# A change to a kernel

A Trainium2 kernel in Tile for eight cores. Each change is traced through the code before it is run; then its result is given, and at the end why.

## The inputs

From the reference program:

~~~python
kernel_name = 'mk_flamingo_gated_d1_seqx_r8_45d129'
~~~

The reference program's inputs, by name, type and shape, before any split over the cores:

~~~text
x: bfloat16 [2, 256, 256]
ctx_512: bfloat16 [2, 512, 64]
g_xattn: bfloat16 [1]
g_ffn: bfloat16 [1]
L0_xattn_Wq: bfloat16 [2048, 256]
L0_xattn_w_kc_q: bfloat16 [16, 128, 192]
L0_xattn_w_kc_kv: bfloat16 [16, 128, 64]
L0_xattn_W_qr: bfloat16 [16, 192, 64]
L0_xattn_W_kr: bfloat16 [16, 64, 64]
L0_xattn_Wo: bfloat16 [256, 2048]
L0_ffn_gate_w: bfloat16 [64, 256]
L0_ffn_gu_w: bfloat16 [64, 128, 256]
L0_ffn_dp_w: bfloat16 [64, 256, 64]
L0_ffn_sh_gate_w: bfloat16 [64, 256]
L0_ffn_sh_up_w: bfloat16 [64, 256]
L0_ffn_sh_down_w: bfloat16 [256, 64]
L0_ffn_sh_gate1_w: bfloat16 [1, 256]
~~~

## The kernel

This version passes the check below.

~~~python
import numpy as np
from concourse import mybir
from concourse.masks import make_identity
AF = mybir.ActivationFunctionType
ALU = mybir.AluOpType
AX = mybir.AxisListType
BF = mybir.dt.bfloat16
F32 = mybir.dt.float32
ALL = ("core_a", "core_b", "hbm")
def input_shard_spec():
    return {
        "x": ("core_a", ("core_b", "hbm"), None),
        "ctx_512": ("core_a", None, None),
        "L0_xattn_Wq": (ALL, None),
        "L0_xattn_w_kc_q": (ALL, None, None),
        "L0_xattn_w_kc_kv": (ALL, None, None),
        "L0_xattn_W_qr": (ALL, None, None),
        "L0_xattn_W_kr": (ALL, None, None),
        "L0_xattn_Wo": (None, ALL),
        "L0_ffn_gu_w": (ALL, None, None),
        "L0_ffn_dp_w": (ALL, None, None),
    }
def rope_table():
    d = np.arange(0, 64, 2, dtype=np.float32)
    inv = 1.0 / 10000.0 ** (d / 64)
    t = np.arange(512, dtype=np.float32)
    fr = t[:, None] * inv[None, :].astype(np.float32)
    sin, cos = np.sin(fr), np.cos(fr)
    sin[:, :16] *= -1.0
    tab = np.stack([cos.reshape(128, 4, 32), sin.reshape(128, 4, 32)], axis=1)
    return np.ascontiguousarray(tab.astype(np.float32)).reshape(128, 256)
ENG = mybir.EngineType
def kernel(tc, ins, outs):
    nc = tc.nc
    tab_d = nc.inline_tensor(rope_table(), name="rope_tab")
    with tc.sbuf_pool(name="sb", bufs=1) as sb, tc.psum_pool(name="ps", bufs=1) as ps:
        with tc.manual_schedule(engines={ENG.PE, ENG.DVE, ENG.Activation, ENG.Pool, ENG.SP}):
            body(tc, nc, ins, outs[0], tab_d, sb, ps)
def body(tc, nc, ins, out, tab_d, sb, ps):
    V, A, G, T = nc.vector, nc.scalar, nc.gpsimd, nc.tensor
    mm = T.matmul
    def S(shape, dt, name):
        return sb.tile(shape, dt, name=name)
    cnt = [0]
    def P(bank, shape=(128, 512), dt=F32):
        cnt[0] += 1
        return ps.tile(list(shape), dt, tag=f"b{bank}", bufs=1, name=f"p{bank}_{cnt[0]}")
    x_own = S([64, 260], BF, "x_own")
    ctx = S([128, 4, 64], BF, "ctx")
    tab = S([128, 2, 4, 32], F32, "tab")
    wq = S([128, 2, 256], BF, "wq")
    wkq = S([128, 2, 192], BF, "wkq")
    wkv = S([128, 2, 64], BF, "wkv")
    wqr = S([96, 2, 2, 64], BF, "wqr")
    wkr = S([64, 2, 64], BF, "wkr")
    wo = S([128, 2, 256], BF, "wo")
    s1 = S([128, 256], BF, "s1")
    s2 = S([65, 256], BF, "s2")
    shd = S([128, 2, 64], BF, "shd")
    guw = S([128, 8, 256], BF, "guw")
    dpw = S([128, 2, 8, 64], BF, "dpw")
    gx = S([128, 2], BF, "gx")
    D1, D2 = nc.sync.dma_start, nc.scalar.dma_start
    A.preload_act_table_set("natural_log_exp_and_others")
    D1(out=x_own[:, 0:256], in_=ins["x"][0])
    D2(out=wqr[:], in_=ins["L0_xattn_W_qr"][:].rearrange("h (c p) r -> p h c r", c=2))
    D1(out=wkr[:], in_=ins["L0_xattn_W_kr"][:].rearrange("h d r -> d h r"))
    D2(out=wkq[:], in_=ins["L0_xattn_w_kc_q"][:].rearrange("h k q -> k h q"))
    D1(out=wq[:], in_=ins["L0_xattn_Wq"][:].rearrange("(h k) d -> k h d", h=2))
    D2(out=ctx[:], in_=ins["ctx_512"][0].rearrange("(p j) d -> p j d", j=4))
    D1(out=tab[:].rearrange("p a j d -> p (a j d)"), in_=tab_d[:])
    D1(out=wo[:], in_=ins["L0_xattn_Wo"][:].rearrange("(c n) k -> n c k", c=2))
    D1(out=gx[:, 0:1], in_=ins["g_xattn"][:].unsqueeze(0).to_broadcast([128, 1]))
    D1(out=gx[:, 1:2], in_=ins["g_ffn"][:].unsqueeze(0).to_broadcast([128, 1]))
    for k in range(2):
        D1(out=guw[:, 4 * k:4 * k + 4], in_=ins["L0_ffn_gu_w"][4 * k:4 * k + 4].rearrange("e i d -> i e d"))
    D1(out=wkv[:], in_=ins["L0_xattn_w_kc_kv"][:].rearrange("h k d -> k h d"))
    D1(out=s1[0:64, :], in_=ins["L0_ffn_gate_w"][:])
    D1(out=s1[64:128, :], in_=ins["L0_ffn_sh_gate_w"][:])
    D1(out=s2[0:64, :], in_=ins["L0_ffn_sh_up_w"][:])
    D1(out=s2[64:65, :], in_=ins["L0_ffn_sh_gate1_w"][:])
    D1(out=shd[:], in_=ins["L0_ffn_sh_down_w"][:].rearrange("(c p) i -> p c i", c=2))
    for c in range(2):
        D1(out=dpw[:, c], in_=ins["L0_ffn_dp_w"][:, 128 * c:128 * c + 128, :].rearrange("e p i -> p e i"))
    ident = S([128, 128], BF, "ident")
    ident2 = S([128, 64], BF, "ident2")
    ones = S([128, 128], BF, "ones")
    sel = S([128, 4, 128], BF, "sel")
    selt = S([128, 3, 128], BF, "selt")
    perm = S([64, 128], BF, "perm")
    i16 = S([128, 16], BF, "i16")
    eps = S([128, 1], F32, "eps")
    wtr = S([128, 8, 64], BF, "wtr")
    q0 = S([128, 8, 64], BF, "q0")
    q1 = S([128, 8, 64], BF, "q1")
    ka0 = S([128, 4, 128], BF, "ka0")
    ka1 = S([128, 4, 128], BF, "ka1")
    kv = S([128, 4, 132], BF, "kv")
    dum = S([128, 512], BF, "dum")
    xnT_all = S([128, 8, 2, 64], BF, "xnT_all")
    o_all = S([128, 8, 260], BF, "o_all")
    xn1T_all = S([128, 8, 2, 64], BF, "xn1T_all")
    rec = S([128, 4, 256], BF, "rec")
    fin_all = [S([48, 8, 256], BF, "fin_all0"), S([16, 8, 256], BF, "fin_all1")]
    V.memset(dum[:], 0.0)
    V.memset(eps[:], 1e-5)
    V.memset(x_own[:, 256:260], 0.0)
    make_identity(nc, ident[:])
    def dummy(n, cols=512, bank=7):
        pd = P(bank)
        for _ in range(n):
            mm(pd[:, 0:cols], dum[:, 0:128], dum[:, 0:cols], start=True, stop=True)
    with tc.collective(
        replica_groups=[list(range(8))],
        shared_outs=[xnT_all[:], o_all[:], xn1T_all[:], rec[:], fin_all[0][:], fin_all[1][:], q0[0:64], q1[64:128], wtr[0:8]],
        sems=10,
    ) as cc:
        sems = cc.sems
        bc = cc.remote_dma_broadcast_einops
        G.memset(ka0[64:128], 1.0)
        G.memset(ka1[0:64], 1.0)
        G.memset(kv[:, :, 128:129], 1.0)
        G.memset(ones[:], 1.0 / 256)
        G.memset(wtr[:], 0.0)
        dummy(7)
        st = S([64, 6], F32, "st")
        ag = S([64, 2], F32, "ag")
        lv = S([64, 2], F32, "lv")
        V.bn_stats(st[:], x_own[:, 0:256])
        V.bn_aggr(ag[:], st[:])
        A.activation(lv[:, 0:1], ag[:, 1:2], AF.Ln, bias=eps[0:64])
        A.activation(lv[:, 1:2], lv[:, 0:1], AF.Exp, scale=-0.5)
        xc = S([64, 256], BF, "xc")
        V.tensor_scalar(xc[:], x_own[:, 0:256], ag[:, 0:1], None, op0=ALU.subtract)
        dg = S([64, 64], BF, "dg")
        V.tensor_scalar(dg[:], ident[0:64, 0:64], lv[:, 1:2], None, op0=ALU.mult)
        wT = S([64, 512], BF, "wT")
        pw = P(2, (64, 512), BF)
        for h in range(2):
            for c in range(2):
                T.transpose(pw[:, 192 * h + 96 * c:192 * h + 96 * c + 96], wqr[:, h, c, :], ident[0:96, 0:96])
        for h in range(2):
            T.transpose(pw[:, 384 + 64 * h:448 + 64 * h], wkr[:, h, :], ident[0:64, 0:64])
        pt = P(6, (128, 2, 64))
        for c in range(2):
            mm(pt[:, c], xc[:, 128 * c:128 * c + 128], dg[:], start=True, stop=True)
        xT = S([128, 2, 64], BF, "xT")
        A.copy(wT[:], pw[:])
        V.tensor_copy(xT[:], pt[:])
        bc(xnT_all[:], xT[:], remote_sem=sems[0], repeat="R p c t -> S p R c t")
        r1 = S([128, 4, 64], F32, "r1")
        r2 = S([128, 4, 64], F32, "r2")
        def pairs(ap):
            return ap.rearrange("p j (a b) -> p j a b", b=2)
        def dup(ap, n):
            return ap.unsqueeze(3).to_broadcast([128, 4, n, 2])
        G.tensor_tensor(pairs(r1[:]), pairs(ctx[:]), dup(tab[:, 0], 32), op=ALU.mult)
        G.tensor_tensor(i16[:], ident[:, 0:16], ident[:, 16:32], op=ALU.add)
        for k in range(2, 8):
            G.tensor_tensor(i16[:], i16[:], ident[:, 16 * k:16 * k + 16], op=ALU.add)
        G.memset(selt[:], 0.0)
        for t in range(3):
            G.tensor_copy(selt[:, t, 16 * t:16 * t + 16], i16[:])
        t1 = S([96, 2, 2, 256], BF, "t1")
        p1 = [P(0, (96, 2, 256)), P(1, (96, 2, 256))]
        for h in range(2):
            for c in range(2):
                mm(p1[h][:, c], wkq[:, h, 96 * c:96 * c + 96], wq[:, h, :], start=True, stop=True)
        p2 = P(3, (96, 2, 2, 64))
        for h in range(2):
            for c in range(2):
                mm(p2[:, h, c], wT[:, 192 * h + 96 * c:192 * h + 96 * c + 96], wT[:, 384 + 64 * h:448 + 64 * h], start=True, stop=True)
        bcw = S([96, 2, 2, 64], BF, "bcw")
        A.copy(t1[:, 0], p1[0][:])
        V.tensor_copy(t1[:, 1], p1[1][:])
        A.copy(bcw[:], p2[:])
        V.tensor_tensor(pairs(r2[:, :, 0:32]), pairs(ctx[:, :, 32:64]), dup(tab[:, 1, :, 0:16], 16), op=ALU.mult)
        V.tensor_tensor(pairs(r2[:, :, 32:64]), pairs(ctx[:, :, 0:32]), dup(tab[:, 1, :, 16:32], 16), op=ALU.mult)
        p3 = [P(4, (128, 2, 64)), P(5, (128, 2, 64))]
        mh = S([128, 2, 128], BF, "mh")
        for c in range(2):
            for h in range(2):
                for k in range(2):
                    mm(p3[c][:, h], t1[:, h, k, 128 * c:128 * c + 128], bcw[:, h, k, :], start=(k == 0), stop=(k == 1))
        A.copy(mh[:, 0].rearrange("p (h k) -> p h k", h=2), p3[0][:])
        V.tensor_copy(mh[:, 1].rearrange("p (h k) -> p h k", h=2), p3[1][:])
        V.tensor_tensor(kv[:, :, 0:64], r1[:], r2[:], op=ALU.add)
        V.tensor_copy(kv[:, :, 64:128], kv[:, :, 0:64])
        cc.wait_inc(sems[0], 16, acquire=[xnT_all[:]])
        pqs = [P(0, (128, 4, 64)), P(1, (128, 4, 64))]
        for k in range(2):
            for c in range(2):
                mm(pqs[k][:], mh[:, c, :], xnT_all[:, 4 * k:4 * k + 4, c, :], start=(c == 0), stop=(c == 1))
        qs = S([128, 8, 64], BF, "qs")
        V.tensor_copy(qs[:, 0:4], pqs[0][:])
        A.copy(qs[:, 4:8], pqs[1][:])
        bc(q0[0:64], qs[0:64], remote_sem=sems[1], rearrange="R p S t -> S p R t")
        bc(q1[64:128], qs[64:128], remote_sem=sems[2], rearrange="R p S t -> S p R t")
        G.tensor_tensor(ident2[:], ident[:, 0:64], ident[:, 64:128], op=ALU.add)
        pkv = P(2, (128, 4, 128), BF)
        for j in range(4):
            T.transpose(pkv[:, j], kv[:, j, 0:128], ident[:])
        V.tensor_copy(ka0[0:64], pkv[0:64])
        A.copy(ka1[64:128], pkv[64:128])
        ga = S([128, 12], F32, "ga")
        tg = S([128, 4], F32, "tg")
        A.activation(ga[:, 0:2], gx[:], AF.Abs)
        A.activation(ga[:, 2:4], ga[:, 0:2], AF.Exp, scale=-2.0)
        A.activation(ga[:, 4:6], gx[:], AF.Sign)
        A.activation(ga[:, 6:8], ga[:, 2:4], AF.Ln, bias=1.0)
        A.activation(ga[:, 8:10], ga[:, 6:8], AF.Exp, scale=-1.0)
        G.tensor_tensor(ga[:, 10:12], ga[:, 2:4], ga[:, 4:6], op=ALU.mult)
        G.tensor_tensor(ga[:, 10:12], ga[:, 4:6], ga[:, 10:12], op=ALU.subtract)
        G.tensor_tensor(tg[:, 0:2], ga[:, 10:12], ga[:, 8:10], op=ALU.mult)
        G.tensor_scalar(tg[:, 2:3], tg[:, 1:2], 0.5, None, op0=ALU.mult)
        po = P(3, (128, 2, 2, 128), BF)
        pm = P(6, (128, 2))
        for h in range(2):
            for c in range(2):
                T.transpose(po[:, h, c], wo[:, c, 128 * h:128 * h + 128], ident[:])
            for c in range(2):
                mm(pm[:, h:h + 1], wo[:, c, 128 * h:128 * h + 128], ones[:, 0:1], start=(c == 0), stop=(c == 1))
        woT = S([128, 2, 260], BF, "woT")
        wom = S([128, 2], F32, "wom")
        V.tensor_copy(wom[:], pm[:])
        V.tensor_copy(woT[:, :, 256:257], wom[:].unsqueeze(2))
        for h in range(2):
            V.tensor_scalar(woT[:, h, 0:256], po[:, h].rearrange("p c n -> p (c n)"), wom[:, h:h + 1], None, op0=ALU.subtract)
        guT = S([128, 4, 2, 2, 128], BF, "guT")
        dT = S([128, 4, 2, 128], BF, "dT")
        ws = S([128, 2, 193], BF, "ws")
        shdT = S([64, 2, 128], BF, "shdT")
        def prep_gu(p, bank, eng):
            pw = P(bank, (128, 2, 2, 128), BF)
            for e in range(2):
                for c in range(2):
                    T.transpose(pw[:, e, c], guw[:, 2 * p + e, 128 * c:128 * c + 128], ident[:])
            if eng is None:
                return pw
            eng(guT[:, p].rearrange("p c g (e i) -> p e (c g) i", e=2), pw[:].rearrange("p e c (g i) -> p e (c g) i", g=2))
        def prep_d(c, bank, eng):
            pw = P(bank, (128, 4, 128), BF)
            for p in range(4):
                T.transpose(pw[:, p], dpw[:, c, 2 * p:2 * p + 2, :].rearrange("p e i -> p (e i)"), ident[:])
            eng(dT[:, :, c, :], pw[:])
        def prep_s(bank):
            pw = P(bank, (128, 1024), BF)
            for c in range(2):
                T.transpose(pw[:, 256 * c:256 * c + 128], s1[:, 128 * c:128 * c + 128], ident[:])
                T.transpose(pw[:, 256 * c + 128:256 * c + 193], s2[:, 128 * c:128 * c + 128], ident[0:65, 0:65])
                T.transpose(pw[0:64, 512 + 128 * c:640 + 128 * c], shd[:, c, :], ident[:])
            return pw
        prep_gu(0, 5, A.copy)
        cc.wait_inc(sems[1], 16, acquire=[q0[0:64]])
        cc.wait_inc(sems[2], 16, acquire=[q1[64:128]])
        nm = S([128, 8], F32, "nm")
        ctxn = S([128, 4, 2, 64], BF, "ctxn")
        ctxT = S([128, 4, 128], BF, "ctxT")
        ex = S([128, 4, 2, 4, 128], BF, "ex")
        def scores(r):
            pa = P(r % 3)
            mm(pa[64:128], q0[0:64, r, :], ka0[0:64].rearrange("p j l -> p (j l)"), start=True, stop=True)
            mm(pa[0:64], q1[64:128, r, :], ka1[64:128].rearrange("p j l -> p (j l)"), start=True, stop=True)
            V.tensor_reduce(nm[:, r:r + 1], pa[:], axis=AX.X, op=ALU.max, negate=True)
        def diag(g):
            rs = slice(2 * g, 2 * g + 2)
            (V if g == 3 else G).tensor_tensor(
                q0[64:128, rs], ident2[64:128].unsqueeze(1).to_broadcast([64, 2, 64]),
                nm[64:128, rs].unsqueeze(2).to_broadcast([64, 2, 64]), op=ALU.mult)
            G.tensor_tensor(q1[0:64, rs], ident2[0:64].unsqueeze(1).to_broadcast([64, 2, 64]),
                            nm[0:64, rs].unsqueeze(2).to_broadcast([64, 2, 64]), op=ALU.mult)
        def expo(g):
            for h, (q, ka) in enumerate(((q0, ka0), (q1, ka1))):
                pb = P(((3, 4), (3, 4), (0, 3), (1, 4))[g][h], (128, 4, 128))
                for j in range(4):
                    mm(pb[:, j], ka[:, j, :], q[:, 2 * g:2 * g + 2, :].rearrange("p r t -> p (r t)"), start=True, stop=True)
                A.activation(ex[:, g, h], pb[:], AF.Exp)
        pcs = {}
        def pv(g):
            pc = P((5, 7, 0, 3)[g], (128, 2, 65))
            pcs[g] = pc
            for h in range(2):
                for j in range(4):
                    mm(pc[:, h], ex[:, g, h, j, :], kv[:, j, 64:129], start=(j == 0), stop=(j == 3))
        def norm(g):
            pc = pcs[g]
            ri = S([128, 2], F32, f"ri{g}")
            V.reciprocal(ri[:], pc[:, :, 64])
            V.tensor_tensor(ctxn[:, g], pc[:, :, 0:64], ri[:].unsqueeze(2).to_broadcast([128, 2, 64]), op=ALU.mult)
        def oproj(gs, bank):
            n = len(gs)
            pct = P(bank, (128, n, 128), BF)
            for i, g in enumerate(gs):
                T.transpose(pct[:, i], ctxn[:, g].rearrange("p h d -> p (h d)"), ident[:])
            V.tensor_copy(ctxT[:, gs[0]:gs[0] + n], pct[:])
        def cols(r):
            return ctxT[:, r // 2, 64 * (r % 2):64 * (r % 2) + 64]
        def oproj2(g):
            for r in (2 * g, 2 * g + 1):
                for c in range(2):
                    mm(pxT[:, c], o_all[:, r, 128 * c:128 * c + 128], cols(r), start=False, stop=(r == 7 and c == 1))
        def resid(g):
            for r in (2 * g, 2 * g + 1):
                mm(px[:], cols(r), o_all[:, r, 0:257], start=False, stop=(r == 7))
        scores(0)
        scores(1)
        po2 = P(4, (128, 257))
        for h in range(2):
            mm(po2[64 * h:64 * h + 64, :], wkv[:, h, :], woT[:, h, 0:257], start=True, stop=True)
        osb = S([128, 260], BF, "osb")
        G.memset(osb[:, 256:260], 0.0)
        A.activation(osb[:, 0:257], po2[:], AF.Copy, scale=tg[:, 0:1])
        bc(o_all[:], osb[:], remote_sem=sems[3], repeat="R p f -> S p R f")
        diag(0)
        scores(2)
        prep_gu(1, 6, A.copy)
        scores(3)
        diag(1)
        scores(4)
        scores(5)
        diag(2)
        expo(0)
        scores(6)
        scores(7)
        diag(3)
        expo(1)
        expo(2)
        pv(0)
        pv(1)
        norm(0)
        norm(1)
        expo(3)
        pxT = P(6, (128, 2, 64))
        for c in range(2):
            mm(pxT[:, c], xc[:, 128 * c:128 * c + 128], ident[0:64, 0:64], start=(c == 0), stop=False)
        pv(2)
        oproj((0, 1), 2)
        norm(2)
        cc.wait_inc(sems[3], 16, acquire=[o_all[:]])
        pv(3)
        norm(3)
        oproj((2,), 1)
        oproj2(0)
        oproj2(1)
        px = P(7, (64, 257))
        mm(px[:], ident[0:64, 0:64], x_own[:, 0:257], start=True, stop=False)
        oproj((3,), 2)
        oproj2(2)
        oproj2(3)
        resid(0)
        resid(1)
        G.memset(perm[:], 0.0)
        G.tensor_copy(perm[:, 0:16], ident[0:64, 48:64])
        G.memset(sel[:], 0.0)
        for p in range(4):
            G.tensor_copy(
                sel[0:8, p, :].rearrange("p (e i) -> p e i", e=2),
                ident[0:8, 2 * p:2 * p + 2].unsqueeze(2).to_broadcast([8, 2, 64]),
            )
        sq = S([128, 2, 64], BF, "sq")
        A.activation(sq[:], pxT[:], AF.Square)
        pvr = P(5, (128, 64))
        for c in range(2):
            mm(pvr[:], ones[:], sq[:, c], start=(c == 0), stop=(c == 1))
        lv2 = S([128, 2, 64], F32, "lv2")
        A.activation(lv2[:, 0], pvr[:], AF.Ln, bias=eps[:])
        A.activation(lv2[:, 1], lv2[:, 0], AF.Exp, scale=-0.5)
        pws = prep_s(1)
        A.copy(ws[:], pws[:, 0:512].rearrange("p (c n) -> p c n", c=2)[:, :, 0:193])
        xn1T = S([128, 2, 64], BF, "xn1T")
        V.tensor_tensor(xn1T[:], pxT[:], lv2[:, 1].unsqueeze(1).to_broadcast([128, 2, 64]), op=ALU.mult)
        bc(xn1T_all[:], xn1T[:], remote_sem=sems[4], repeat="R p c t -> S p R c t")
        prep_gu(2, 3, V.tensor_copy)
        prep_d(0, 0, A.copy)
        pr = P(5, (64, 193))
        for c in range(2):
            mm(pr[:], xn1T[:, c, :], ws[:, c, :], start=(c == 0), stop=(c == 1))
        pw3 = prep_gu(3, 4, None)
        resid(2)
        resid(3)
        t8 = S([64, 8], F32, "t8")
        V.max(t8[:], pr[:, 0:64])
        nmx = S([64, 1], F32, "nmx")
        V.tensor_scalar(nmx[:], t8[:, 0:1], -1.0, None, op0=ALU.mult)
        xm = S([64, 1], F32, "xm")
        V.tensor_copy(xm[:], px[:, 256:257])
        V.tensor_copy(shdT[:].rearrange("p c n -> p (c n)"), pws[0:64, 512:768])
        V.tensor_copy(guT[:, 3].rearrange("p c g (e i) -> p e (c g) i", e=2), pw3[:].rearrange("p e c (g i) -> p e (c g) i", g=2))
        le = S([64, 64], F32, "le")
        A.activation(le[:], pr[:, 0:64], AF.Exp, bias=nmx[:])
        A.preload_act_table_set("silu_and_others")
        wu = S([64, 64], F32, "wu")
        wsum = S([64, 2], F32, "wsum")
        V.scalar_tensor_tensor(wu[:], pr[:, 0:64], t8[:, 7:8], le[:], op0=ALU.is_ge, op1=ALU.mult, accum_out=wsum[:, 0:1])
        V.reciprocal(wsum[:, 1:2], wsum[:, 0:1])
        wn = S([64, 64], BF, "wn")
        V.tensor_scalar(wn[:], wu[:], wsum[:, 1:2], tg[0:64, 1:2], op0=ALU.mult, op1=ALU.mult)
        prep_d(1, 3, V.tensor_copy)
        dummy(1, 512, 0)
        cc.wait_inc(sems[4], 16, acquire=[xn1T_all[:]])
        xv = xn1T_all[:].rearrange("p r c (t i) -> p c t r i", t=4)
        wv = wtr[:].rearrange("p r (t i) -> p t r i", t=4)
        its, iws, sgs, pds, pus, wbs = {}, {}, {}, {}, {}, {}
        part = S([128, 4, 256], BF, "part")
        TS = (slice(0, 3), slice(3, 4))
        NT = (3, 1)
        def flat(ap):
            return ap.rearrange("p t r i -> p (t r i)")
        def gate(f, p):
            pg = P(p % 2, (128, NT[f], 8, 16))
            for c in range(2):
                mm(pg[:], guT[:, p, c, 0, :], xv[:, c, TS[f]], start=(c == 0), stop=(c == 1))
            sgs[f, p] = S([128, 128 * NT[f]], BF, f"sg{f}{p}")
            A.activation(sgs[f, p][:], flat(pg[:]), AF.Silu)
        def up(f, p, mul=True):
            pu = P(2 + p % 2, (128, NT[f], 8, 16))
            for c in range(2):
                mm(pu[:], guT[:, p, c, 1, :], xv[:, c, TS[f]], start=(c == 0), stop=(c == 1))
            pus[f, p] = pu
            if mul:
                upm(f, p)
        def upm(f, p):
            its[f, p] = S([128, 128 * NT[f]], BF, f"it{f}{p}")
            V.tensor_tensor(its[f, p][:], flat(pus[f, p][:]), sgs[f, p][:], op=ALU.mult)
        def wgt(f, p):
            pwb = P(4 + p % 2, (128, NT[f], 8, 16))
            mm(pwb[:], sel[:, p, :], wv[:, TS[f]], start=True, stop=True)
            wbs[f, p] = S([128, 128 * NT[f]], BF, f"wb{f}{p}")
            A.copy(wbs[f, p][:], flat(pwb[:]))
        def iw(f, p):
            iws[f, p] = S([128, 128 * NT[f]], BF, f"iw{f}{p}")
            V.tensor_tensor(iws[f, p][:], its[f, p][:], wbs[f, p][:], op=ALU.mult)
        def down(f, p):
            d = dT[:, p].rearrange("p c n -> p (c n)")
            if f == 0:
                if p == 0:
                    pds[0] = [P(6, (128, 2, 256)), P(7, (128, 256))]
                for t in range(3):
                    o = pds[0][0][:, t] if t < 2 else pds[0][1][:]
                    mm(o, iws[0, p][:, 128 * t:128 * t + 128], d, start=(p == 0 and t != 1), stop=(p == 3 and t != 0))
            else:
                if p == 0:
                    pds[1] = [P(0, (128, 128)), P(5, (128, 128))]
                for k in range(2):
                    mm(pds[1][k][:], iws[1, p], d[:, 128 * k:128 * k + 128], start=(p == 0), stop=(p == 3))
        def send(f):
            if f == 0:
                A.copy(part[:, 0:2], pds[0][0][:])
                V.tensor_copy(part[:, 2], pds[0][1][:])
            else:
                V.tensor_copy(part[:, 3, 0:128], pds[1][0][:])
                A.copy(part[:, 3, 128:256], pds[1][1][:])
            bc(rec[:, TS[f]], part[:, TS[f]], remote_sem=sems[6 + f],
               rearrange="R (S i) t f -> S (R i) t f", sizes={"S": 8})
        pfs = {}
        def base(f):
            if f == 0:
                pfs[0] = [P(1, (128, 256))]
            else:
                pfs[1] = [P(3, (128, 256))]
            n = 256 // len(pfs[f])
            for k, pf in enumerate(pfs[f]):
                cs = slice(n * k, n * k + n)
                mm(pf[:], ident[0:64, :] if f == 0 else perm[:], x1[:, cs], start=True, stop=False)
                mm(pf[:], shiT[:, 48 * f:48 * f + 128], shdT[:].rearrange("p c n -> p (c n)")[:, cs], start=False, stop=False)
        def combine(f):
            cc.wait_inc(sems[6 + f], 16, acquire=[rec[:, TS[f]]])
            n = 256 // len(pfs[f])
            rows = 16 * NT[f]
            fin = S([rows, 256], BF, f"fin{f}")
            for k, pf in enumerate(pfs[f]):
                cs = slice(n * k, n * k + n)
                for t in range(NT[f]):
                    mm(pf[:], selt[:, t, :], rec[:, 3 * f + t, cs], start=False, stop=(t == NT[f] - 1))
            for k, pf in enumerate(pfs[f]):
                cs = slice(n * k, n * k + n)
                A.copy(fin[:, cs], pf[0:rows])
            bc(fin_all[f][:], fin[:], remote_sem=sems[8 + f], repeat="R p f -> S p R f")
        def gate1():
            pg = P(0, (128, 4, 128))
            for p in range(4):
                for c in range(2):
                    mm(pg[:, p].rearrange("p (r i) -> p r i", i=16), guT[:, p, c, 0, :], xn1T_all[:, :, c, 48:64], start=(c == 0), stop=(c == 1))
            sgs[1] = S([128, 4, 128], BF, "sg1")
            A.activation(sgs[1][:], pg[:], AF.Silu)
        def wgt1():
            pwb = P(4, (128, 4, 128))
            for p in range(4):
                mm(pwb[:, p].rearrange("p (r i) -> p r i", i=16), sel[:, p, :], wtr[:, :, 48:64], start=True, stop=True)
            wbs[1] = S([128, 4, 128], BF, "wb1")
            A.copy(wbs[1][:], pwb[:])
        def up1():
            pu = P(2, (128, 4, 128))
            for p in range(4):
                for c in range(2):
                    mm(pu[:, p].rearrange("p (r i) -> p r i", i=16), guT[:, p, c, 1, :], xn1T_all[:, :, c, 48:64], start=(c == 0), stop=(c == 1))
            it = S([128, 4, 128], BF, "it1")
            w = S([128, 4, 128], BF, "iw1")
            for k in range(2):
                V.tensor_tensor(it[:, 2 * k:2 * k + 2], pu[:, 2 * k:2 * k + 2], sgs[1][:, 2 * k:2 * k + 2], op=ALU.mult)
            for k in range(2):
                V.tensor_tensor(w[:, 2 * k:2 * k + 2], it[:, 2 * k:2 * k + 2], wbs[1][:, 2 * k:2 * k + 2], op=ALU.mult)
            for p in range(4):
                iws[1, p] = w[:, p]
        gate(0, 0)
        pwt = P(4, (64, 64), BF)
        T.transpose(pwt[:], wn[:], ident[0:64, 0:64])
        up(0, 0, False)
        wts = S([64, 64], BF, "wts")
        V.tensor_copy(wts[:], pwt[:])
        bc(wtr[0:8], wts[:], remote_sem=sems[5], rearrange="R (S e) t -> S e R t", sizes={"S": 8})
        upm(0, 0)
        x1 = S([64, 256], BF, "x1")
        A.activation(x1[:], px[:, 0:256], AF.Identity, bias=xm[:])
        gate(0, 1)
        up(0, 1)
        shs = S([64, 64], BF, "shs")
        sm = S([64, 2], F32, "sm")
        A.activation(shs[:], pr[:, 64:128], AF.Silu)
        A.activation(sm[:, 0:1], pr[:, 192:193], AF.Tanh, scale=0.5)
        A.activation(sm[:, 1:2], sm[:, 0:1], AF.Identity, bias=tg[0:64, 2:3], scale=tg[0:64, 2:3])
        gate(0, 2)
        up(0, 2)
        cc.wait_inc(sems[5], 16, acquire=[wtr[0:8]])
        wgt(0, 0)
        iw(0, 0)
        shi = S([64, 64], BF, "shi")
        V.scalar_tensor_tensor(shi[:], pr[:, 128:192], sm[:, 1:2], shs[:], op0=ALU.mult, op1=ALU.mult)
        gate(0, 3)
        up(0, 3)
        wgt(0, 1)
        iw(0, 1)
        wgt(0, 2)
        iw(0, 2)
        down(0, 0)
        wgt(0, 3)
        iw(0, 3)
        psi = P(3, (64, 64), BF)
        T.transpose(psi[:], shi[:], ident[0:64, 0:64])
        shiT = S([64, 176], BF, "shiT")
        G.memset(shiT[:, 64:176], 0.0)
        V.tensor_copy(shiT[:, 0:64], psi[:])
        gate1()
        down(0, 1)
        down(0, 2)
        down(0, 3)
        send(0)
        wgt1()
        up1()
        base(0)
        base(1)
        for p in range(4):
            down(1, p)
        send(1)
        combine(0)
        combine(1)
        for f in range(2):
            cc.wait_inc(sems[8 + f], 16, acquire=[fin_all[f][:]])
    ov = out[:, :, :].rearrange("b (r t) d -> t (b r) d", t=64)
    nc.scalar.dma_start(out=ov[0:48], in_=fin_all[0][:])
    nc.sync.dma_start(out=ov[48:64], in_=fin_all[1][:])
~~~

## The check

Each version is built for the chip and then run in the instruction-level simulator with its race detector on. The run must end, and the outputs must be finite and agree with the reference within bounds. A version can fail by a data race, a semaphore race, a deadlock, NaN or inf, wrong values, a read of memory that it has not written, or a refusal by the build. The simulator fills memory that was never written with NaN and refuses most reads of bytes that still belong to an earlier tile. Tile gives a tile its slot at its first write; tiles of one tag take their slots in the order in which the code first writes them, while other ready work may be reordered; a deadlock over slots is found when the kernel is built.

## Change 1, to the kernel above

~~~diff
--- before.py
+++ after.py
@@ -242,13 +242,19 @@
             pw = P(bank, (128, 4, 128), BF)
             for p in range(4):
                 T.transpose(pw[:, p], dpw[:, c, 2 * p:2 * p + 2, :].rearrange("p e i -> p (e i)"), ident[:])
+            if eng is None:
+                return pw
             eng(dT[:, :, c, :], pw[:])
         def prep_s(bank):
-            pw = P(bank, (128, 1024), BF)
+            pw = P(bank, (128, 512), BF)
             for c in range(2):
                 T.transpose(pw[:, 256 * c:256 * c + 128], s1[:, 128 * c:128 * c + 128], ident[:])
                 T.transpose(pw[:, 256 * c + 128:256 * c + 193], s2[:, 128 * c:128 * c + 128], ident[0:65, 0:65])
-                T.transpose(pw[0:64, 512 + 128 * c:640 + 128 * c], shd[:, c, :], ident[:])
+            V.tensor_copy(ws[:], pw[:].rearrange("p (c n) -> p c n", c=2)[:, :, 0:193])
+        def prep_sd(bank):
+            pw = P(bank, (64, 256), BF)
+            for c in range(2):
+                T.transpose(pw[:, 128 * c:128 * c + 128], shd[:, c, :], ident[:])
             return pw
         prep_gu(0, 5, A.copy)
         cc.wait_inc(sems[1], 16, acquire=[q0[0:64]])
@@ -347,8 +353,6 @@
         oproj((3,), 2)
         oproj2(2)
         oproj2(3)
-        resid(0)
-        resid(1)
         G.memset(perm[:], 0.0)
         G.tensor_copy(perm[:, 0:16], ident[0:64, 48:64])
         G.memset(sel[:], 0.0)
@@ -359,32 +363,31 @@
             )
         sq = S([128, 2, 64], BF, "sq")
         A.activation(sq[:], pxT[:], AF.Square)
+        prep_s(1)
         pvr = P(5, (128, 64))
         for c in range(2):
             mm(pvr[:], ones[:], sq[:, c], start=(c == 0), stop=(c == 1))
         lv2 = S([128, 2, 64], F32, "lv2")
         A.activation(lv2[:, 0], pvr[:], AF.Ln, bias=eps[:])
         A.activation(lv2[:, 1], lv2[:, 0], AF.Exp, scale=-0.5)
-        pws = prep_s(1)
-        A.copy(ws[:], pws[:, 0:512].rearrange("p (c n) -> p c n", c=2)[:, :, 0:193])
         xn1T = S([128, 2, 64], BF, "xn1T")
         V.tensor_tensor(xn1T[:], pxT[:], lv2[:, 1].unsqueeze(1).to_broadcast([128, 2, 64]), op=ALU.mult)
         bc(xn1T_all[:], xn1T[:], remote_sem=sems[4], repeat="R p c t -> S p R c t")
         prep_gu(2, 3, V.tensor_copy)
         prep_d(0, 0, A.copy)
+        pws = prep_sd(1)
+        resid(0)
         pr = P(5, (64, 193))
         for c in range(2):
             mm(pr[:], xn1T[:, c, :], ws[:, c, :], start=(c == 0), stop=(c == 1))
         pw3 = prep_gu(3, 4, None)
+        resid(1)
         resid(2)
         resid(3)
         t8 = S([64, 8], F32, "t8")
         V.max(t8[:], pr[:, 0:64])
         nmx = S([64, 1], F32, "nmx")
         V.tensor_scalar(nmx[:], t8[:, 0:1], -1.0, None, op0=ALU.mult)
-        xm = S([64, 1], F32, "xm")
-        V.tensor_copy(xm[:], px[:, 256:257])
-        V.tensor_copy(shdT[:].rearrange("p c n -> p (c n)"), pws[0:64, 512:768])
         V.tensor_copy(guT[:, 3].rearrange("p c g (e i) -> p e (c g) i", e=2), pw3[:].rearrange("p e c (g i) -> p e (c g) i", g=2))
         le = S([64, 64], F32, "le")
         A.activation(le[:], pr[:, 0:64], AF.Exp, bias=nmx[:])
@@ -395,8 +398,8 @@
         V.reciprocal(wsum[:, 1:2], wsum[:, 0:1])
         wn = S([64, 64], BF, "wn")
         V.tensor_scalar(wn[:], wu[:], wsum[:, 1:2], tg[0:64, 1:2], op0=ALU.mult, op1=ALU.mult)
-        prep_d(1, 3, V.tensor_copy)
-        dummy(1, 512, 0)
+        pwd = prep_d(1, 3, None)
+        xm = S([64, 1], F32, "xm")
         cc.wait_inc(sems[4], 16, acquire=[xn1T_all[:]])
         xv = xn1T_all[:].rearrange("p r c (t i) -> p c t r i", t=4)
         wv = wtr[:].rearrange("p r (t i) -> p t r i", t=4)
@@ -509,44 +512,48 @@
         wts = S([64, 64], BF, "wts")
         V.tensor_copy(wts[:], pwt[:])
         bc(wtr[0:8], wts[:], remote_sem=sems[5], rearrange="R (S e) t -> S e R t", sizes={"S": 8})
-        upm(0, 0)
-        x1 = S([64, 256], BF, "x1")
-        A.activation(x1[:], px[:, 0:256], AF.Identity, bias=xm[:])
-        gate(0, 1)
-        up(0, 1)
+        V.tensor_copy(dT[:, :, 1, :], pwd[:])
+        V.tensor_copy(xm[:], px[:, 256:257])
         shs = S([64, 64], BF, "shs")
         sm = S([64, 2], F32, "sm")
+        A.activation(sm[:, 0:1], pr[:, 192:193], AF.Tanh, scale=0.5)
         A.activation(shs[:], pr[:, 64:128], AF.Silu)
-        A.activation(sm[:, 0:1], pr[:, 192:193], AF.Tanh, scale=0.5)
-        A.activation(sm[:, 1:2], sm[:, 0:1], AF.Identity, bias=tg[0:64, 2:3], scale=tg[0:64, 2:3])
-        gate(0, 2)
-        up(0, 2)
+        V.tensor_copy(shdT[:].rearrange("p c n -> p (c n)"), pws[:])
+        G.tensor_scalar(sm[:, 1:2], sm[:, 0:1], 1.0, tg[0:64, 2:3], op0=ALU.add, op1=ALU.mult)
+        upm(0, 0)
+        gate(0, 1)
+        up(0, 1, False)
+        shi = S([64, 64], BF, "shi")
+        V.scalar_tensor_tensor(shi[:], pr[:, 128:192], sm[:, 1:2], shs[:], op0=ALU.mult, op1=ALU.mult)
+        upm(0, 1)
+        x1 = S([64, 256], BF, "x1")
         cc.wait_inc(sems[5], 16, acquire=[wtr[0:8]])
         wgt(0, 0)
         iw(0, 0)
-        shi = S([64, 64], BF, "shi")
-        V.scalar_tensor_tensor(shi[:], pr[:, 128:192], sm[:, 1:2], shs[:], op0=ALU.mult, op1=ALU.mult)
-        gate(0, 3)
-        up(0, 3)
+        gate(0, 2)
+        up(0, 2)
         wgt(0, 1)
         iw(0, 1)
-        wgt(0, 2)
-        iw(0, 2)
-        down(0, 0)
-        wgt(0, 3)
-        iw(0, 3)
         psi = P(3, (64, 64), BF)
         T.transpose(psi[:], shi[:], ident[0:64, 0:64])
         shiT = S([64, 176], BF, "shiT")
         G.memset(shiT[:, 64:176], 0.0)
         V.tensor_copy(shiT[:, 0:64], psi[:])
+        A.activation(x1[:], px[:, 0:256], AF.Identity, bias=xm[:])
+        gate(0, 3)
+        down(0, 0)
+        up(0, 3)
+        wgt(0, 2)
+        iw(0, 2)
+        down(0, 1)
+        wgt(0, 3)
+        iw(0, 3)
         gate1()
-        down(0, 1)
         down(0, 2)
+        wgt1()
+        up1()
         down(0, 3)
         send(0)
-        wgt1()
-        up1()
         base(0)
         base(1)
         for p in range(4):
~~~

### Trace

1. Hunks in order.
 - `prep_d`: `eng is None` now returns the tile.
 - `prep_s`: tile shrinks to (128, 512) BF and its copy to `ws` moves to DVE. New `prep_sd`: a (64, 256) BF tile for the `shd` transposes.
 - `resid(0)`, `resid(1)` leave their place after `oproj2(3)` (bank 7, `px`).
 - `prep_s(1)` moves before `pvr`; `prep_sd(1)` and `resid(0)` come before `pr`, `resid(1)` after `pw3`. The `xm` and `shdT` copies leave.
 - `prep_d(1, 3, None)` becomes `pwd`; the dummy on bank 0 goes.
 - FFN section: DVE copies of `pwd`, `xm`, `pws` come after the `wtr` broadcast; `sm` column 1 moves to Pool; `shi`, `x1`, `psi`, the gates, ups, wgts, downs, `wgt1` and `up1` are reordered.

2. New `prep_s`. Per c the transposes write columns 256c..256c+127 and 256c+128..256c+192; the copy reads 0:193 of each 256, which is exactly those. 512 BF columns are 1 KiB, inside one bank. The 65-wide transpose has an odd count, and the Trainium skill says a 2-byte transpose then zeroes the half-word after the last element. For c=0 that is column 193, which nothing reads. Column 256 is untouched.

3. New `prep_sd`. `shd[:, c, :]` is [128, 64], so its transpose is [64, 128] into `pw[:, 128 * c:128 * c + 128]`. Both c fill 256 columns, and `shdT` flattened is [64, 256]. Shapes agree, and all bytes read are written.

4. Bank 1. Order of tiles: `oproj((2,),1)`, `prep_s`, `prep_sd`, `gate(0,1)`, `gate(0,3)`, `base(0)`. Is each freed before PE blocks on it? The first is freed by the `ctxT` copy. `prep_s` is freed by the DVE `ws` copy, which needs only transposes of `s1` and `s2`. `pws` is freed by `V.tensor_copy(shdT..., pws[:])`, which stands in DVE order after `wts`, the `dT` copy and `xm`. So `wts` must not need a PE instruction that itself waits for bank 1.

5. `wts` reads `pwt`, whose declaration is `pwt = P(4, (64, 64), BF)`: bank 4. The earlier bank 4 tile is `pw3`, read by the `guT[:, 3]` copy, ahead of `wn` on DVE. PE's transpose therefore waits only for `wn`. DVE passes `wts`, `pwd`, `xm`, `pws`; then PE enters `gate(0,1)`. No cycle through bank 1.

6. Bank 3. Tiles: `prep_gu(2,3)`, `pwd`, `up(0,1)`, `psi`, `up(0,3)`, `base(1)`. `pwd` is released by `V.tensor_copy(dT[:, :, 1, :], pwd[:])`, ahead of `up(0,1)`. `up(0,1, False)` leaves its read to `upm(0, 1)`, which DVE meets after `shi`. Does `shi` wait on something behind `psi`? It reads `pr`, `shs` (ACT) and `sm` column 1 (Pool). ACT produces tanh and `shs` directly after the first gate's Silu, so none of this needs later PE work. `psi` is then freed by the `shiT` copy, before `up(0,3)`.

7. Bank 5: `pvr`, `pr`, `wgt(0,1)`, `wgt(0,3)`, `pds[1][1]`. The last reader of `pr` is `shi`, in code before `wgt(0, 1)`. `pvr` is read by Ln before `pr`.

8. Bank 7: `px` stays open until `resid(3)`. Its matmuls run r=0 to 7 after the `start=True` residual, with stop at r=7. Nothing else is written in bank 7 meanwhile, so the zero region is not cleared by another group. Readers: `xm` after `resid(3)`, and `x1` on ACT. `down(0, 0)` allocates bank 7 after the `x1` activation; ACT reaches `x1` after `wb00`, `sg02`, `wb01`, all fed by PE instructions ahead of `down(0, 0)`. Bank 6's `pxT` has its last reader in `xn1T`, long before.

9. Banks 0, 2, 4 by hand.
 - Bank 0: `prep_d(0)` by ACT copy, `gate(0,0)`, `gate(0,2)`, `gate1`, `pds[1][0]`; each release is the Silu preceding the next tile.
 - Bank 2: `up(0,0)` is freed by `upm(0, 0)`, now after `shdT` but before `up(0, 2)`; then `up1` waits for `upm(0,2)`, earlier on DVE.
 - Bank 4: `pwt`, `wgt(0,0)`, `wgt(0,2)`, `wgt1`; ACT copies free them in order.

10. The tail. PE runs `down(0,2)`, `wgt1`, `up1`, `down(0,3)`. `down(0,3)` needs `iw03`, which stands on DVE before `it1`; `up1` needs no result of `down(0,3)`. `send(0)` reads banks 6 and 7 after p=3. Down's p order is still 0,1,2,3, with start and stop flags unaltered. `down(0,0)` reads `dT` c=1 after its DVE copy, a tracked tile dependency.

11. Values. The old gate was tanh·t + t with t = `tg[0:64, 2:3]`; the new one is (tanh + 1)·t with `op0=ALU.add, op1=ALU.mult`, the same number. Operands are SBUF, F32, on Pool, so the ban on Pool in PSUM is respected. `shi` has one PSUM tensor input, `pr`; `shs` is SBUF.

12. Is Pool order a hazard? `sm` waits for ACT tanh, and the `shiT` memset follows. Tanh waits for `pr` and ACT order. Its input is ready before the gate.

13. Semaphores: `sems[5]` still has its broadcast ahead of its wait, and the awaited broadcast depends on `wn` and `pwt` only. Indices and counts of all waits are unaltered. The removed dummy carried no wait; `gate(0,0)` gets its own slot wait on `prep_d(0)`'s ACT copy.

14. Weighing. The riskiest new accesses are the delayed PSUM reads of `pwd` and `pws` behind `wts`. They are closed by `pwt` being on bank 4 and by the two DVE copies standing before `gate(0, 1)` and `up(0, 1, False)`. No unwritten read, cycle or altered value appears; the version is expected to pass.

Verdict before the run: it passes the check (chance of passing: 82 in 100).

### Result

The version passed the check.

## Why change 1 passed

A near version deadlocked:

~~~text
concourse.bass_interp.DeadlockException: Deadlock detected!
Tile p1_53_598 (needed by I-599, InstMatmult from kernel.py::415) is waiting for a slot of tag 'b1' of pool 'ps' (bufs=1); all of that tag's slots are held by p1_46_535.
If the tiles on a line above must be live at the same time, raise bufs= for their tag or give some of them another tag.
Core 0, ins I-600, InstMatmult from kernel.py::415 deadlocked waiting for instruction I-599, InstMatmult from kernel.py::415 to start in instruction I-600
Core 0, ins I-602, InstActivation from kernel.py::417 deadlocked waiting for instruction I-600, InstMatmult from kernel.py::415 to complete in instruction I-602
[cut]
~~~

From that version to this one:

~~~diff
--- before.py
+++ after.py
@@ -519,4 +519,5 @@
         A.activation(sm[:, 0:1], pr[:, 192:193], AF.Tanh, scale=0.5)
         A.activation(shs[:], pr[:, 64:128], AF.Silu)
+        V.tensor_copy(shdT[:].rearrange("p c n -> p (c n)"), pws[:])
         G.tensor_scalar(sm[:, 1:2], sm[:, 0:1], 1.0, tg[0:64, 2:3], op0=ALU.add, op1=ALU.mult)
         upm(0, 0)
@@ -540,5 +541,4 @@
         V.tensor_copy(shiT[:, 0:64], psi[:])
         A.activation(x1[:], px[:, 0:256], AF.Identity, bias=xm[:])
-        V.tensor_copy(shdT[:].rearrange("p c n -> p (c n)"), pws[:])
         gate(0, 3)
         down(0, 0)
~~~

The riskiest place is bank 1. `pws` takes the only `b1` slot at `prep_sd(1)`, and the next `b1` tile is that of `gate(0, 1)`. PE cannot pass that gate until the DVE copy `V.tensor_copy(shdT[:].rearrange("p c n -> p (c n)"), pws[:])` has read `pws`. In this version the copy stands before `upm(0, 0)`. The DVE work in front of it (`wts`, the `dT` copy, `xm`) needs only PE work issued before `gate(0, 1)`, so the slot comes free.

In the near version the copy stood after the `shiT` copy. Ahead of it on DVE were `upm(0, 1)`, which needs `up(0, 1, False)`, and the `shiT` copy, which needs the `psi` transpose. PE issues both after `gate(0, 1)`, so the cycle closes. The message fits: `p1_53_598` waits for `b1` held by `p1_46_535`. Counting `P` calls on from `prep_sd` as 46 gives `pr` 47, `pw3` 48, `pwd` 49, `gate(0,0)` 50, `pwt` 51, `up(0,0)` 52 and `gate(0,1)` 53.

The rule comes from the code (`bufs=1` per tag, in-order engines) and from the message. The deadlock was found while building, so the near version was never run.

On a chip. No chip run of this version is shown, and a pass in the simulator leaves that open.

The trace in hindsight. Step 4 decided it, with step 5: it asked what stands before the `pws` copy on DVE and found nothing that waits for bank 1. Step 6 applied the same test to bank 3.

Step 9 is false for bank 4, "ACT copies free them in order": `pwt` is freed by the DVE copy `V.tensor_copy(wts[:], pwt[:])`; ACT copies free only the wgt tiles.

Step 13 is false in "The removed dummy carried no wait": `dummy(1, 512, 0)` took a `b0` tile and so waited for the `prep_d(0, 0, A.copy)` slot. `gate(0, 0)` inherits that wait, as the step itself adds.

Step 11's "the same number" holds only algebraically. The old form was one fused multiply-add, and the new one adds 1 before it multiplies, so the last bits may differ; the run stayed within bounds.

The pass settles the slot-order doubts, because a deadlock over slots would have been found when the kernel was built.

To carry over. When a PSUM evacuation is moved later under a tag with `bufs=1` and `tc.manual_schedule` keeps the engines in written order, as here, list everything ahead of it on its engine and check that none of it needs work that PE issues at or after the tag's next tile.
